# A change to a kernel

A Trainium2 kernel in raw Bass. Each change is traced through the code before it is run; then its result is given, and at the end why.

## The inputs

From the reference program:

~~~python
kernel_name = 'mk_conv_seq_d4_conv_nchw128_r2_a26876'
~~~

The reference program's inputs, by name, type and shape:

~~~text
x: float32 [4, 64, 32, 32]
L0_conv_w1: float32 [64, 64]
L0_conv_b1: float32 [64]
L0_conv_w2: float32 [64, 64]
L0_conv_b2: float32 [64]
L0_conv_w3: float32 [64, 64]
L0_conv_b3: float32 [64]
L0_conv_wd1: float32 [64, 64]
L0_conv_bd1: float32 [64]
L0_conv_wd2: float32 [64, 64]
L0_conv_bd2: float32 [64]
L0_conv_alpha: float32 []
L1_conv_w1: float32 [64, 64, 3, 3]
L1_conv_alpha1: float32 [1]
L1_conv_gamma1: float32 [64]
L1_conv_beta1: float32 [64]
L1_conv_w2: float32 [64, 64, 3, 3]
L1_conv_alpha2: float32 [1]
L1_conv_gamma2: float32 [64]
L1_conv_beta2: float32 [64]
L2_conv_w1: float32 [64, 64, 3, 3]
L2_conv_w2: float32 [64, 64, 3, 3]
L2_conv_gamma1: float32 [64]
L2_conv_beta1: float32 [64]
L2_conv_mean1: float32 [64]
L2_conv_var1: float32 [64]
L2_conv_gamma2: float32 [64]
L2_conv_beta2: float32 [64]
L2_conv_mean2: float32 [64]
L2_conv_var2: float32 [64]
L3_conv_w1: float32 [16, 64]
L3_conv_g1: float32 [16]
L3_conv_b1: float32 [16]
L3_conv_x_min: float32 [16, 4]
L3_conv_x_max: float32 [16, 4]
L3_conv_y_min: float32 [16, 4]
L3_conv_y_max: float32 [16, 4]
L3_conv_g2: float32 [64]
L3_conv_b2: float32 [64]
~~~

## The kernel

This version passes the check below. Parts that the changes do not touch are left out, as marked.

~~~python
from contextlib import ExitStack
import concourse.bass as bass
# ... lines 3 to 8 stand in the diff
NB, C, H, W = 4, 64, 32, 32
S2 = W // 2
# ... lines 11 to 18 stand in the diff
QN, QP = -4.0, 3.0
LEVELS = 15.0
LSQ_G = float((C * C * 9 * QP) ** -0.5)
(P_B1, P_B2, P_B3, P_BD1, P_BD2, P_ALPHA, P_LA, P_L1G, P_L1B, P_L2G, P_L2B, P_L2M, P_L2V, P_G1, P_BT1,
# ... lines 23 to 29 left out
WARM = 10
RELU_DVE = (0, 8)
DIRECT = 3
D_AFTER = 5
# ... lines 34 to 47 stand in the diff
    uses = [("C", 0), ("B", 0)]
    for b in range(NB):
        for t in range(JT):
            uses.append(("S", b * JT + t))
# ... lines 52 to 56 left out
def build(nc, x, wa, wconv, par, cst, out):
# ... lines 58 to 64 left out
    with ExitStack() as ctx:
        def sb(name, shape, dt=F32):
            return ctx.enter_context(nc.sbuf_tensor(name, [128] + shape, dt))
        def sem(name):
            return ctx.enter_context(nc.semaphore(name))
        def sems(name, n):
            return [sem(f"{name}{i}") for i in range(n)]
# ... lines 72 to 81 stand in the diff
        wraw = sb("wraw", [4, NA + NBW])
        wtmp = sb("wtmp", [2, NA + NBW])
        w1f = sb("w1f", [OC])
        w1p = sb("w1p", [3, OC], BF16)
# ... lines 86 to 118 left out
        def sa(name, shape, dt=F32):
            return att.enter_context(nc.sbuf_tensor(name, [128] + shape, dt))
# ... lines 121 to 151 left out
        y2 = sb("y2", [NB, HALF])
        y3 = sb("y3", [NB, HALF])
        tmp = sb("tmp", [2, HALF])
        tmpo = sb("tmpo", [2, HALF])
        x15 = sb("x15", [NB, HALF])
        q_in = sb("q_in", [2, HALF], BF16)
        xi = sb("xi", [NB, HALF], BF16)
        hs = sb("hs", [HALF])
        hblk = sb("hblk", [OC, 128])
        edge_buf = [rows_w[:].rearrange("q o n -> q (o n)")] + [box_t[:, i, :] for i in range(3)]
        xf, fo, ts = (box_t[:, i, :].rearrange("q (o n) -> q o n", o=OC) for i in range(3))
        ps = ctx.enter_context(nc.psum_tensor("ps", [128, 8, 512], F32))
        def slot(u):
# ... lines 165 to 182 stand in the diff
        c_hi, c_top, c_res, c_mid, c_lo = (sem(n) for n in ("c_hi", "c_top", "c_res", "c_mid", "c_lo"))
        par_in, wa_in, cst_in, wconv_in = (sem(n) for n in ("par_in", "wa_in", "cst_in", "wconv_in"))
        w_sum, w_fold, w_parts, biases = (sem(n) for n in ("w_sum", "w_fold", "w_parts", "biases"))
        warm_zero, w_half, first_ready, first_act, bhalf_ready = (sem(n) for n in (
            "warm_zero", "w_half", "first_ready", "first_act", "bhalf_ready"))
        wsrc_in, edge_sum, edge_clip = sem("wsrc_in"), sem("edge_sum"), sem("edge_clip")
        act_step, d_done = sem("act_step"), sem("d_done")
# ... lines 190 to 200 stand in the diff
        ev_var, ev_sqrt, ev_ready = sem("ev_var"), sem("ev_sqrt"), sem("ev_ready")
        bn_mv, bn_avg, bn_var, bn_sqrt, bn_ready = (sems(n, 2) for n in (
            "bn_mv", "bn_avg", "bn_var", "bn_sqrt", "bn_ready"))
        sum_ready = sem("sum_ready")
        q_relu, q_int, q_ready = sem("q_relu"), sem("q_int"), sem("q_ready")
        x15_ready, xi_ready = sem("x15_ready"), sem("xi_ready")
        h_raw, h_mv, h_avg, h_var, h_vavg, h_ve, h_sqrt, h_ab, h_ready = (sem(n) for n in (
            "h_raw", "h_mv", "h_avg", "h_var", "h_vavg", "h_ve", "h_sqrt", "h_ab", "h_ready"))
        tr_ready, hblk_act, hblk_dve = sem("tr_ready"), sem("hblk_act"), sem("hblk_dve")
        t_ready, ts_act, f_ready = sem("t_ready"), sem("ts_act"), sem("f_ready")
        xt_ready, xf_ready = sem("xt_ready"), sem("xf_ready")
        f_stat, f_avg, f_sqr, f_vavg, f_ve, f_sqrt, f_bias, f_scale, f_add, f_out = (sem(n) for n in (
            "f_stat", "f_avg", "f_sqr", "f_vavg", "f_ve", "f_sqrt", "f_bias", "f_scale", "f_add", "f_out"))
# ... lines 214 to 220 stand in the diff
            sp.dma_start(xd[0:64, 0, :], x[:, 0:HW]).then_inc(x_in[0], 16)
            sp.dma_start(xd[64:128, 0, :], x[:, 0:HW]).then_inc(x_in[0], 16)
            sp.dma_start(consts[:], cst).then_inc(cst_in, 16)
# ... lines 224 to 235 left out
        def _(pe):
            mm = nc.tensor.matmul
            pe.wait_ge(warm_zero, 1)
            for _ in range(WARM):
                mm(ps[:, 6, :], warm[:, 0:128], warm, start=True, stop=True)
            def project_first(kind):
                o = slot((kind, 0))
                w0 = 0 if kind == "B" else 128
                for h in range(2):
                    cols = slice(512 * h, 512 * h + 512)
                    mm(o[:, cols], whalf[:, w0:w0 + 128], xd[:, 0, cols], start=True, stop=True)\
                        .then_inc(first_ready, 1)
            def wait_slot(n):
                if n >= 3:
                    if n < 5:
                        pe.wait_ge(first_act, 2 * (n - 2))
                    elif uses[n - 3][0] == "D":
# ... lines 253 to 255 left out
            def project(n, kind, b):
# ... lines 257 to 260 left out
                elif b == 1:
# ... lines 262 to 264 left out
                if kind == "D":
                    if b == 0:
                        pe.wait_ge(w_half, 3)
                    for t in range(JT):
                        cols = slice(128 * t, 128 * t + 128)
                        v = o[:, 64 * t:64 * t + 64]
                        if b < PLAIN:
                            last = mm(v, xd[:, b, cols], whalf[:, 320:384], start=True, stop=True)
                            continue
                        mm(v, x12[:, b - PLAIN, cols], w11[:, 320:384], start=True, stop=False)
                        mm(v, x12[:, b - PLAIN, cols], w22[:, 320:384], start=False, stop=False)
                        last = mm(v, x13[:, b - PLAIN, cols], w31[:, 320:384], start=False, stop=True)
                    last.then_inc(d_ready, 1)
                    return
                w0 = 0 if kind == "B" else 128
                for h in range(2):
                    cols = slice(512 * h, 512 * h + 512)
                    if b < PLAIN:
                        last = mm(o[:, cols], whalf[:, w0:w0 + 128], xd[:, b, cols], start=True, stop=True)
                        continue
                    mm(o[:, cols], w11[:, w0:w0 + 128], x12[:, b - PLAIN, cols], start=True, stop=False)
                    mm(o[:, cols], w22[:, w0:w0 + 128], x12[:, b - PLAIN, cols], start=False, stop=False)
                    last = mm(o[:, cols], w31[:, w0:w0 + 128], x13[:, b - PLAIN, cols], start=False, stop=True)
                last.then_inc(bc_ready, 1)
            def scores(n, g):
# ... lines 290 to 293 left out
                elif g == DIRECT or t == 0:
# ... lines 295 to 297 left out
                if g < DIRECT:
                    for h in range(2):
                        cols = slice(512 * h, 512 * h + 512)
                        last = mm(slot(("S", g))[:, cols], bhalf[:, 128 * g:128 * g + 128], c32[:, cols],
                                  start=True, stop=True)
                    last.then_inc(s_ready, 1)
                    return
                o = slot(("S", g))
                j = slice(128 * t, 128 * t + 128)
                for w, m in ((b11, c12), (b22, c12), (b31, c13)):
                    for h in range(2):
                        last = mm(o[:, 512 * h:512 * h + 512], w[:, b % 2, j], m[:, b % 2, 512 * h:512 * h + 512],
                                  start=w is b11, stop=w is b31)
                last.then_inc(s_ready, 1)
            def values(g):
                b, t = divmod(g, JT)
                y = ps[:, 6 + b % 2, :]
                if t == 0:
# ... lines 316 to 319 left out
                    for n, (w, m) in enumerate(terms):
                        for p in range(2):
                            mm(y[64 * p:64 * p + 64, :], w[:, 256:320], m[:, 512 * p:512 * p + 512],
                               start=n == 0, stop=False)
                pe.wait_ge(dz_ready, g + 1)
                for p in range(2):
                    last = mm(y[64 * p:64 * p + 64, :], dz[:, g % 4, :], probs[:, g % 3, 512 * p:512 * p + 512],
                              start=False, stop=t == JT - 1)
                last.then_inc(pv_done, 1)
# ... lines 329 to 333 left out
            mm(ps[:, 7, 0:64], wsrc[0:64, 0:128], wsp[0:64, 256:320], start=True, stop=True)
            mm(ps[:, 7, 64:128], b3b[0:64, :], wsp[0:64, 256:320], start=True, stop=True).then_inc(w_fold, 1)
            for n, (kind, i) in enumerate(uses):
                if n < 2:
                    continue
                if kind == "S":
                    scores(n, i)
                    if i >= LAG:
# ... lines 342 to 379 stand in the diff
                pe.wait_ge(bn_mv[k], 1)
# ... lines 381 to 409 stand in the diff
                col = xi[:, b, :].rearrange("q (r s) -> q r s", s=S2)[:, :, s]
                pick = ident_bf[:].rearrange("q (p o x) -> q p o x", p=2, x=BOX)
                for x_ in range(BOX):
                    last = mm(ps[32 * x_:32 * x_ + 32, BANKS[1][b], 32 * s:32 * s + 32], col, pick[:, :, :, x_],
                              start=True, stop=True)
                return last
            def bottleneck(b):
                pe.wait_ge(xi_ready, b + 1)
                for i in range(3):
                    last = mm(ps[32 * b:32 * b + 32, H_BANK, :], wp[:, i, :], xi[:, b, :], start=i == 0, stop=i == 2)
                return last
            def residuals(b, h):
                for s in range(8 * h, 8 * h + 8):
# ... lines 423 to 431 stand in the diff
            keep_busy(5, BANKS[0][3])
            bottleneck(3).then_inc(h_raw, 1)
            residuals(1, 0)
            residuals(1, 1)
            pe.wait_ge(h_mv, 1)
            mm(ps[:, AVG_BANK, 0:2], consts[:, K_AVG8:K_AVG8 + 128], hmv[:], start=True, stop=True).then_inc(h_avg, 1)
            keep_busy(3, BANKS[0][3])
            pe.wait_ge(h_var, 1)
            mm(ps[:, HT_BANK, 0:1], consts[:, K_AVG8:K_AVG8 + 128], h_v[:], start=True, stop=True).then_inc(h_vavg, 1)
            residuals(2, 0)
            residuals(2, 1)
            keep_busy(3, BANKS[0][3])
            pe.wait_ge(h_ready, 1)
            for sq in range(4):
                cols = slice(128 * sq, 128 * sq + 128)
                last = mm(ps[:, HT_BANK, cols], hs[:, cols], consts[:, K_ID:K_ID + 128], start=True, stop=True)
            last.then_inc(tr_ready, 1)
            residuals(3, 0)
            residuals(3, 1)
            keep_busy(2, BANKS[0][3])
# ... lines 452 to 455 left out
            def box_rows(g):
                pe.wait_ge(xf_ready, g + 1)
                for o in range(4 * g, 4 * g + 4):
                    last = mm(ps[:, BANKS[1][g], 128 * (o % 4):128 * (o % 4) + 128], hblk[:, o, :], rows_w[:, o, :],
                              start=True, stop=True)
                last.then_inc(t_ready, 1)
            def box_columns(g):
                pe.wait_ge(ts_act, g + 1)
                for o in range(4 * g, 4 * g + 4):
                    for x_ in range(BOX):
                        last = mm(ps[32 * x_:32 * x_ + 32, BANKS[0][g], 128 * (o % 4):128 * (o % 4) + 128],
                                  ts[:, o, 32 * x_:32 * x_ + 32],
                                  cols_blk[:, BOX * o + x_].rearrange("q b j -> q (b j)"), start=True, stop=True)
                last.then_inc(f_ready, 1)
# ... lines 470 to 478 left out
            avg, means, variances = consts[:, K_AVGQ:K_AVGQ + 128], ps[:, BANKS[1][0], 0:OC], ps[:, BANKS[1][1], 0:OC]
            mm(means, avg, st2[:, :, 1], start=True, stop=False)
            mm(means, avg, st2[:, :, 4], start=False, stop=True).then_inc(f_avg, 1)
            mm(variances, avg, st2[:, :, 2], start=True, stop=False)
            mm(variances, avg, st2[:, :, 5], start=False, stop=False)
            pe.wait_ge(f_sqr, 1)
            mm(variances, avg, f_sq[:, :, 0], start=False, stop=False)
            mm(variances, avg, f_sq[:, :, 1], start=False, stop=True).then_inc(f_vavg, 1)
        @block.scalar
        def _(act):
# ... lines 489 to 491 left out
            def run(o, i, f, **kw):
                return nc.scalar.activation(o, i, f, **kw)
            def x_first(b):
                act.wait_ge(x_in[b], 32)
                run(x13[:, b - PLAIN, :], xd[:, b, :], ACT.Copy).then_inc(x_cast, 1)
            def first_out(kind, h):
                cols = slice(512 * h, 512 * h + 512)
                act.wait_ge(first_ready, 1 + h + 2 * (kind == "B"))
                o = slot((kind, 0))[:, cols]
                if kind == "C":
                    act.wait_ge(biases, 2)
                    run(c32[:, cols], o, ACT.Identity, bias=nb2[:], scale=-1.0).then_inc(first_act, 1)
                else:
                    run(b32[:, cols], o, ACT.Identity, bias=parm[:, P_B1:P_B1 + 1]).then_inc(first_act, 1)
            def b_out(b):
                act.wait_ge(b_res, b)
                act.wait_ge(bc_ready, 2 * b - 1)
                run(b32[:], slot(("B", b)), ACT.Identity, bias=parm[:, P_B1:P_B1 + 1]).then_inc(act_step, 1)
                act.wait_ge(act_step, act_after[("B", b)])
                run(b11[:, b % 2, :], b32[:], ACT.Copy).then_inc(b_hi, 1)
            def b_repeat(b):
                run(b31[64:128, b % 2, :], b32[64:128, :], ACT.Copy).then_inc(b_rep, 1)
            def c_out(b):
                act.wait_ge(c_res, b)
                act.wait_ge(bc_ready, 2 * b)
                run(c32[:], slot(("C", b)), ACT.Identity, bias=nb2[:], scale=-1.0).then_inc(act_step, 1)
            def c_repeat(b):
                act.wait_ge(act_step, act_after[("C", b)])
                run(c12[0:64, b % 2, :], c32[0:64, :], ACT.Copy).then_inc(c_top, 1)
            def exponentials(g):
                act.wait_ge(max_ready, g + 1)
                if g >= 3:
                    act.wait_ge(pv_done, g - 2)
# ... lines 525 to 531 stand in the diff
                image_out(0, b, ps[:, 6 + b % 2, :], ACT.Identity, bias=bd[:])
            act.wait_ge(warm_zero, 1)
            run(zsum[:, 0:1], warm[:, 0:1], ACT.Exp)
# ... lines 535 to 540 left out
            run(c12[0:64, 0, :], c32[0:64, :], ACT.Copy).then_inc(c_top, 1)
            run(b11[:, 0, :], b32[:], ACT.Copy).then_inc(b_hi, 1)
            run(b31[64:128, 0, :], b32[64:128, :], ACT.Copy).then_inc(b_rep, 1)
            for kind, i in uses:
# ... lines 545 to 560 left out
                if i == NB * JT - 3:
                    act.wait_ge(wconv_in, 16)
                    run(wraw[:, 2:4, 0:512], wraw[:, 2:4, 0:512], ACT.Tanh).then_inc(tanh_done, 1)
            block0_out(NB - 1)
            act.wait_ge(ev_var, 1)
            run(ev_rstd[:], ev_var_r[:], ACT.Sqrt).then_inc(ev_sqrt, 1)
            act.wait_ge(bn_var[0], 1)
            run(bn_rstd[:, 0:1], bn_recip[:, 0:1], ACT.Sqrt).then_inc(bn_sqrt[0], 1)
            act.wait_ge(bn_ready[0], 2)
            for b in range(NB):
                image_out(1, b, ps[:, BANKS[0][b], :], ACT.Relu, bias=bn_b[:, 0:1], scale=bn_a[:, 0:1])
            act.wait_ge(cols_ready, 1)
            for b in range(NB):
                run(cols_blk[:, :, b, :], box_t[:, 2, :].rearrange("q (k j) -> q k j", j=W), ACT.Copy,
                    scale=consts[:, K_MASK + b:K_MASK + b + 1]).then_inc(cols_placed, 1)
            act.wait_ge(bn_var[1], 1)
            run(bn_rstd[:, 1:2], bn_recip[:, 1:2], ACT.Sqrt).then_inc(bn_sqrt[1], 1)
            act.wait_ge(bn_ready[1], 2)
            act.wait_ge(ev_ready, 1)
            def inner(b):
                act.wait_ge(conv_done[2], b + 1)
# ... lines 582 to 602 stand in the diff
                    .then_inc(x15_ready, 1)
            outer_out(0)
            outer_out(1)
            outer_out(2)
            scaled(0)
            inner(0)
# ... lines 609 to 618 stand in the diff
                act.wait_ge(xt_ready, 2 * (b + 1))
                run(xf[:, :, 32 * b:32 * b + 32], ps[:, BANKS[1][b], :].rearrange("q (j o) -> q o j", o=OC), ACT.Copy,
                    scale=1.0 / LEVELS).then_inc(xf_ready, 1)
            def rows_out(g):
                act.wait_ge(t_ready, g + 1)
                run(ts[:, 4 * g:4 * g + 4, :].rearrange("q o n -> q (o n)"), ps[:, BANKS[1][g], :], ACT.Copy)\
# ... lines 625 to 628 left out
            run(h_rstd[:], h_recip[:], ACT.Sqrt).then_inc(h_sqrt, 1)
            act.wait_ge(h_ab, 2)
            run(hs[:].rearrange("q (s r) -> q r s", r=H), ps[:, H_BANK, :].rearrange("q (r s) -> q r s", s=S2),
                ACT.Relu, bias=h_b[:], scale=h_a[:]).then_inc(h_ready, 1)
            x_out(2)
            act.wait_ge(hblk_zero, 1)
            act.wait_ge(tr_ready, 1)
            for q in range(2):
                rows = slice(32 * q, 32 * q + 32)
                run(hblk[rows, :, rows], ps[rows, HT_BANK, :].rearrange("q (m o) -> q o m", o=OC), ACT.Copy)\
# ... lines 639 to 643 left out
            run(f_rstd[:], f_recip[:], ACT.Sqrt).then_inc(f_sqrt, 1)
            act.wait_ge(f_bias, 1)
            for o in range(OC):
                if o not in RELU_DVE:
                    act.wait_ge(f_add, o + 1)
                    run(fo[:, o, :], fo[:, o, :], ACT.Relu, bias=f_b[:, o:o + 1]).then_inc(f_out, 1)
        @block.vector
        def _(dve):
            V = nc.vector
            links = [0]
            def link(ins):
                links[0] += 1
# ... lines 656 to 670 stand in the diff
            V.tensor_scalar(nb2[:], parm[:, P_B2:P_B2 + 1], -1.0, None, ALU.mult).then_inc(biases, 1)
            V.tensor_tensor(bd[:], parm[:, P_BD1:P_BD1 + 1], parm[:, P_BD2:P_BD2 + 1], ALU.add).then_inc(biases, 1)
            V.tensor_copy(b3b, parm[:, P_B3:P_B3 + 1].to_broadcast([128, 128])).then_inc(w_sum, 1)
# ... lines 674 to 683 left out
            def weight_parts():
                dve.wait_ge(w_fold, 1)
                alpha = parm[:, P_ALPHA:P_ALPHA + 1]
                link(V.tensor_scalar(wsp[:, 320:384], ps[:, 7, 0:64], alpha, None, ALU.mult))
                link(V.tensor_scalar(brow[:], ps[:, 7, 64:128], alpha, None, ALU.mult))
# ... lines 689 to 691 left out
                link(V.tensor_tensor(wr[:], wsp[:], w11[:], ALU.subtract))
                V.tensor_copy(w22[:], wr[:]).then_inc(w_parts, 1)
                dve.wait_ge(w_parts, 2)
                V.tensor_tensor(w31[0:64, :], wr[0:64, :], w22[0:64, :], ALU.subtract).then_inc(w_parts, 1)
# ... lines 696 to 714 left out
            def normalise(g):
# ... lines 716 to 719 left out
                if t == 0:
                    dve.wait_ge(d_done, b + 1)
                if g >= 4:
# ... lines 723 to 755 stand in the diff
                link(V.tensor_tensor(lsq[:], la, lsq_t[:], ALU.subtract))
                link(V.tensor_tensor(lsq[:], lsq_t[:], lsq[:], ALU.add))
                link(V.reciprocal(lsq_r[:], lsq[:]))
# ... lines 759 to 762 left out
            def lsq_round(k):
                dve.wait_ge(wconv_in, 16)
                dve.wait_ge(wq_zero, 1)
                w = wtmp[:, k, :]
                link(V.tensor_scalar(w, wraw[:, k, :], lsq_r[:, k:k + 1], QP, ALU.mult, ALU.min))
                link(V.tensor_scalar(w, w, QN, MAGIC, ALU.max, ALU.add))
                V.tensor_scalar(wq[:, k, 0:3, :], w[:, 0:NA].rearrange("q (a n) -> q a n", n=128), MAGIC, None,
                                ALU.subtract).then_inc(wq_ready[k], 3)
# ... lines 771 to 777 stand in the diff
                    .then_inc(wmax_part, 1)
            def tanh_scale():
                dve.wait_ge(wmax_done, 1)
                link(V.tensor_scalar(wden[:], wmax_all[:], 2.0, None, ALU.mult))
                link(V.reciprocal(wden[:], wden[:]))
            def tanh_weights(k):
                n = NA + 128
                w = wtmp[:, k - 2, 0:n]
                dve.wait_ge(wq_ready[k - 2], 5)
                link(V.tensor_scalar(w, wraw[:, k, 0:n], wden[:, k - 2:k - 1], 0.5, ALU.mult, ALU.add))
                link(V.tensor_scalar(w, w, LEVELS, MAGIC, ALU.mult, ALU.add))
                V.tensor_scalar(wq[:, k, 0:3, :], w[:, 0:NA].rearrange("q (a n) -> q a n", n=128), MAGIC,
                                LEVELS / 2, ALU.subtract, ALU.subtract).then_inc(wq_ready[k], 3)
# ... lines 791 to 800 stand in the diff
                V.tensor_scalar(v, v, 0.0, 1.0, ALU.max, ALU.min).then_inc(edge_clip, 1)
            def half_of_b():
                dve.wait_ge(first_act, 3)
# ... lines 804 to 807 left out
            for kind, i in uses:
# ... lines 809 to 828 left out
                if b + 2 < NB:
                    if t == (5 if b == 0 else 0):
                        x_top_copy(b + 2)
# ... lines 832 to 843 stand in the diff
                    lsq_round(0)
                if i == 16:
                    lsq_side(0)
                if i == 25:
                    lsq_round(1)
                if i == 26:
                    lsq_side(1)
# ... lines 851 to 861 stand in the diff
                c = slice(k, k + 1)
                avg = ps[:, BANKS[1 - k][0], 0:2]
                V.bn_aggr(mv[:, k, :], st[:, k].rearrange("q b n -> q (b n)")).then_inc(bn_mv[k], 1)
                dve.wait_ge(bn_avg[k], 1)
                dve.wait_ge(bn_mv[k], 1)
                link(V.tensor_tensor(bn_dev[:, c], mv[:, k, 0:1], avg[:, 0:1], ALU.subtract))
# ... lines 868 to 876 left out
            def inner_normalisation():
# ... lines 878 to 881 left out
                link(V.tensor_tensor(ev_add[:], eb, ev_shift[:], ALU.subtract))
                link(V.tensor_scalar(ev_bias[:], ev_add[:], LEVELS, None, ALU.mult))
                link(V.tensor_scalar(ev_scale[:, 0:1], ev_gain[:, 0:1], 2.0, None, ALU.mult))
                V.tensor_scalar(ev_scale[:, 1:2], ev_gain[:, 1:2], 2.0 / LEVELS, None, ALU.mult).then_inc(ev_ready, 1)
                dve.wait_ge(ev_ready, 1)
            def link_stats(k, b):
                dve.wait_ge(conv_done[k], b + 1)
                link(V.bn_stats(st[:, k, b, :], ps[:, BANKS[k][b], :]))
            for b in range(NB - 1):
                link_stats(0, b)
            inner_normalisation()
# ... lines 893 to 911 stand in the diff
                    dve.wait_ge(gen[2], b - 1)
                V.scalar_tensor_tensor(tmp[:, b % 2, :], ps[:, BANKS[1][b], :], bn_a[:, 1:2], y1[:, b, :],
                                       ALU.mult, ALU.add).then_inc(sum_ready, 1)
            def round_inner(b):
                v = tmp[:, b % 2, :]
# ... lines 917 to 927 stand in the diff
                dve.wait_ge(x15_ready, b + 1)
                link(V.scalar_tensor_tensor(v, ps[:, BANKS[1][b], :], ev_scale[:, 1:2], x15[:, b, :],
# ... lines 930 to 947 stand in the diff
            outer(1)
            round_inner(3)
            outer(2)
            outer(3)
            dve.wait_ge(h_raw, 1)
            link(V.bn_stats(hst[:], ps[:, H_BANK, :]))
# ... lines 954 to 956 left out
            link(V.tensor_tensor(h_dev[:], hmv[:, 0:1], ps[:, AVG_BANK, 0:1], ALU.subtract))
            V.scalar_tensor_tensor(h_v[:], h_dev[:], h_dev[:], hmv[:, 1:2], ALU.mult, ALU.add).then_inc(h_var, 1)
            link(V.tensor_scalar(h_gain[:], parm[:, P_G1:P_G1 + 1], 1.0 / LEVELS, None, ALU.mult))
            link(V.scalar_tensor_tensor(h_mg[:], ps[:, AVG_BANK, 0:1], -1.0, h_gain[:], ALU.mult, ALU.mult))
            dve.wait_ge(h_vavg, 1)
            link(V.tensor_scalar(h_ve_t[:], ps[:, HT_BANK, 0:1], LEVELS ** -2, EPS, ALU.mult, ALU.add))
# ... lines 963 to 967 left out
            dve.wait_ge(hblk_zero, 1)
            dve.wait_ge(tr_ready, 1)
            for q in range(2, 4):
                rows = slice(32 * q, 32 * q + 32)
                V.tensor_copy(hblk[rows, :, rows], ps[rows, HT_BANK, :].rearrange("q (m o) -> q o m", o=OC))\
                    .then_inc(hblk_dve, 1)
            for o in range(OC):
                if o % 4 == 0:
                    dve.wait_ge(f_ready, o // 4 + 1)
                last = V.bn_stats(st2[:, o, :], ps[:, BANKS[0][o // 4], 128 * (o % 4):128 * (o % 4) + 128])
            last.then_inc(f_stat, 1)
            dve.wait_ge(f_avg, 1)
            dve.wait_ge(f_stat, 1)
            link(V.tensor_copy(f_mean[:], ps[:, BANKS[1][0], 0:OC]))
            link(V.tensor_tensor(f_dev[:], st2[:, :, 1:5:3], f_mean[:].unsqueeze(2).to_broadcast([128, OC, 2]),
                                 ALU.subtract))
# ... lines 984 to 986 left out
            link(V.tensor_scalar(f_v[:], ps[:, BANKS[1][1], 0:OC], 1.0 / 64, EPS, ALU.mult, ALU.add))
# ... lines 988 to 993 left out
            for o in range(OC):
                V.scalar_tensor_tensor(fo[:, o, :], ps[:, BANKS[0][o // 4], 128 * (o % 4):128 * (o % 4) + 128],
# ... lines 996 to 1004 left out
        def _(pool):
            G = nc.gpsimd
            links = [0]
            def link(ins):
# ... lines 1009 to 1015 stand in the diff
            pool.wait_ge(id_ready, 1)
            def x_residual(b):
                pool.wait_ge(x_cast, b - PLAIN + 1)
                G.tensor_tensor(rx[64:128, :], xd[64:128, b, :], x13[64:128, b - PLAIN, :], ALU.subtract)\
                    .then_inc(x_res, 1)
                pool.wait_ge(x_res, b - PLAIN + 1)
            def x_third(b):
                pool.wait_ge(x_mid, b - PLAIN + 1)
                G.tensor_tensor(x13[64:128, b - PLAIN, :], rx[64:128, :], x12[64:128, b - PLAIN, :], ALU.subtract)\
                    .then_inc(x_parts, 1)
                pool.wait_ge(x_parts, b - PLAIN + 1)
            def b_residual(b):
                pool.wait_ge(b_hi, b + 1)
                G.tensor_tensor(rb[:], b32[:], b11[:, b % 2, :], ALU.subtract).then_inc(b_res, 1)
                pool.wait_ge(b_res, b + 1)
            def b_third(b):
                pool.wait_ge(b_mid, b + 1)
                G.tensor_tensor(b31[0:64, b % 2, :], rb[0:64, :], b22[0:64, b % 2, :], ALU.subtract)\
                    .then_inc(b_lo, 1)
                pool.wait_ge(b_lo, b + 1)
            def c_residual(b):
                pool.wait_ge(c_hi, b + 1)
                G.tensor_tensor(rc[64:128, :], c32[64:128, :], c13[64:128, b % 2, :], ALU.subtract)\
                    .then_inc(c_res, 1)
                pool.wait_ge(c_res, b + 1)
            def c_third(b):
                pool.wait_ge(c_mid, b + 1)
# ... lines 1043 to 1058 stand in the diff
                                consts[:, table:table + W].unsqueeze(1).to_broadcast([128, C, W]), ALU.add)\
                    .then_inc(edge_sum, 1)
                pool.wait_ge(edge_sum, i + 1)
# ... lines 1062 to 1067 left out
            link(G.memset(wp[:], 0.0))
            link(G.tensor_copy(w1p[:, 0, :], w1))
            link(G.tensor_tensor(w1f[:], w1, w1p[:, 0, :], ALU.subtract))
            link(G.tensor_copy(w1p[:, 1, :], w1f[:]))
            link(G.tensor_tensor(w1p[:, 2, :], w1f[:], w1p[:, 1, :], ALU.subtract))
            link(G.tensor_copy(wp[0:64, :, 0:OC], w1p[0:64]))
            G.tensor_copy(wp[64:128, :, OC:2 * OC], w1p[64:128]).then_inc(wp_ready, 1)
# ... lines 1075 to 1080 left out
            x_third(2)
            x_residual(3)
            b_residual(2)
            x_third(3)
# ... lines 1085 to 1102 stand in the diff
            pool.wait_ge(edge_clip, 2)
            G.tensor_tensor(edge_buf[0], edge_buf[0], edge_buf[1], ALU.subtract).then_inc(rows_ready, 1)
            pool.wait_ge(rows_ready, 1)
            pool.wait_ge(edge_clip, 4)
            G.tensor_tensor(edge_buf[3], edge_buf[2], edge_buf[3], ALU.subtract).then_inc(cols_ready, 1)
            pool.wait_ge(cols_ready, 1)
# ... lines 1109 to 1117 stand in the diff
    q = np.arange(128)
    k[:, K_ID:K_ID + 128] = np.eye(128)
    k[:, K_AVG2:K_AVG2 + 128] = (q[:, None] % 64 == q[None] % 64) / 2
    k[:, K_AVG8:K_AVG8 + 128] = (q[:, None] % 16 == q[None] % 16) / 8
# ... lines 1122 to 1131 left out
def kernel(**inputs):
# ... lines 1133 to 1136 left out
    x = a["x"].reshape(NB, C, H, S2, 2).transpose(1, 0, 4, 2, 3).reshape(C, NB * HW)
# ... lines 1138 to 1142 left out
    def taps(w, picks):
        t = w.transpose(1, 2, 3, 0)
        return np.concatenate([np.concatenate([t[:, kh, kw, :] for kh, kw in picks[p]], axis=1) for p in range(2)])
    col = {(0, 0): 1, (1, 0): 2, (0, 1): 0, (1, 1): 1}
    main = [[(kh, col[i, o]) for kh in range(3) for o in range(2)] for i in range(2)]
    side1 = [[(kh, 2) for kh in range(3)], [(kh, 0) for kh in range(3)]]
    side2 = [[(0, 2), (1, 2), (2, 2)], [(1, 0), (2, 0), (0, 0)]]
    wconv = np.concatenate([taps(a[n], [m + s for m, s in zip(main, side)]) for n, side in (
# ... lines 1151 to 1172 left out
    got = r.results[0]["out"].reshape(BOX, H, OC, NB, W)
    return np.ascontiguousarray(got.transpose(3, 2, 0, 1, 4)).reshape(NB, C, H, W)
~~~

## The check

Each version is built for the chip and then run in the instruction-level simulator with its race detector on. The run must end, and the outputs must be finite and agree with the reference within bounds. A version can fail by a data race, a semaphore race, a deadlock, NaN or inf, wrong values, a read of memory that it has not written, or a refusal by the build. The simulator fills memory that was never written with NaN and refuses most reads of bytes that still belong to an earlier tile.

## Change 1, to the kernel above

~~~diff
--- before.py
+++ after.py
@@ -3,6 +3,7 @@
 from concourse import mybir
 F32 = mybir.dt.float32
 BF16 = mybir.dt.bfloat16
+F32R = mybir.dt.float32r
 ALU = mybir.AluOpType
 ACT = mybir.ActivationFunctionType
 AX = mybir.AxisListType
@@ -11,8 +12,8 @@
 HW = H * W
 HALF = H * S2
 JT = HW // 128
-RP = H + 2
-PAD = RP * S2
+PITCH = S2 + 1
+PAD = 1 + (H + 2) * PITCH + 1
 OC, BOX = 16, 4
 EPS = 1e-5
 MAGIC = 12582912.0
@@ -34,14 +35,10 @@
 PLAIN = 2
 H_BANK, HT_BANK, AVG_BANK = 6, 4, 5
 BANKS = ((6, 4, 5, 0), (7, 1, 2, 3))
-ORDER_1 = ((0, 0), (1, 0), (0, 1), (1, 1), (0, 2), (2, 0), (2, 1), (1, 2), (3, 0), (3, 1), (2, 2), (3, 2))
-ORDER_2 = ((2, 0, 0), (2, 0, 1), (2, 1, 0), (2, 0, 2), (2, 1, 1), (2, 2, 0), (2, 2, 1), (2, 1, 2), (2, 3, 0),
-           (3, 0, 0), (2, 2, 2), (2, 3, 1), (3, 1, 0), (2, 3, 2))
+PAIRS = ((0, 1), (2, 3))
 LAG = 2
 def c_after(b):
     return DIRECT if b == 0 else 2
-def gpsimd_sides(k, b):
-    return (k == 0 and b < NB - 1) or (k == 2 and b < 2)
 def b_after(b):
     return 1 if b == 0 else 0
 def attention_uses():
@@ -72,10 +69,9 @@
         parm = sb("parm", [P_COLS])
         consts = sb("consts", [K_COLS])
         ident_bf = sb("ident_bf", [128], BF16)
-        wq = sb("wq", [4, 6, 128], BF16)
-        parts = sb("parts", [3, NB, 2, PAD], BF16)
-        wside = sb("wside", [3, 3, 2, 64], BF16)
-        res = sb("res", [2, HALF])
+        wq = sb("wq", [4, 6, 128], F32R)
+        img = sb("img", [2, NB, PAD], F32R)
+        spin = sb("spin", [512], BF16)
         y1 = sb("y1", [NB, HALF])
         box_t = sb("box_t", [3, C * H])
         rows_w = sb("rows_w", [OC, BOX * H])
@@ -165,18 +161,11 @@
             n = slot_of[u]
             return ps[:, 2 * n:2 * n + 2, :].rearrange("q a n -> q (a n)")
         y_of = (y1, y2, y3)
-        def main(i, b):
-            return parts[:, i, b, 0, S2:S2 + HALF]
-        def side(i, b, half, skew):
-            place = 2 if i == 2 else half
-            q = slice(64 * half, 64 * half + 64)
-            to_q = slice(64 * (1 - half), 64 * (1 - half) + 64) if i == 1 else q
-            first = 0 if (skew and half) else S2
-            o = parts[to_q, place, b, 1, first:first + HALF].rearrange("q (r s) -> q r s", s=S2)
-            to, of = (slice(1, S2), slice(0, S2 - 1)) if half else (slice(0, S2 - 1), slice(1, S2))
-            def moved(t):
-                return t[q].rearrange("q (r s) -> q r s", s=S2)[:, :, of]
-            return o[:, :, to], moved
+        def image(part, b, kh=1, ds=0, q=slice(0, 128)):
+            first = 1 + PITCH * kh + ds
+            return img[q, part, b, first:first + H * PITCH].rearrange("q (r s) -> q r s", s=PITCH)[:, :, 0:S2]
+        def as_rows(t):
+            return t.rearrange("q (r s) -> q r s", s=S2)
         x_in = sems("x_in", NB)
         x_cast, x_top, x_res, x_mid, x_parts = (sem(n) for n in ("x_cast", "x_top", "x_res", "x_mid", "x_parts"))
         b_hi, b_res, b_mid, b_lo, b_rep = (sem(n) for n in ("b_hi", "b_res", "b_mid", "b_lo", "b_rep"))
@@ -190,11 +179,10 @@
         bc_ready, d_ready, s_ready = sem("bc_ready"), sem("d_ready"), sem("s_ready")
         max_ready, rz_ready, dz_ready, pv_done = sem("max_ready"), sem("rz_ready"), sem("dz_ready"), sem("pv_done")
         gen = sems("gen", 3)
-        main_done, side_done, r_done = sems("main_done", 3), sems("side_done", 3), sem("r_done")
+        hi_done, lo_done = sem("hi_done"), sem("lo_done")
         conv_done = sems("conv_done", 4)
         wq_ready = sems("wq_ready", 4)
-        wq_zero, borders_zero, skew_zero, hblk_zero = (sem(n) for n in (
-            "wq_zero", "borders_zero", "skew_zero", "hblk_zero"))
+        wq_zero, borders_zero, hblk_zero = (sem(n) for n in ("wq_zero", "borders_zero", "hblk_zero"))
         tanh_done, wmax_part, wmax_done = sem("tanh_done"), sem("wmax_part"), sem("wmax_done")
         rows_ready, cols_ready, cols_placed = sem("rows_ready"), sem("cols_ready"), sem("cols_placed")
         wp_ready, id_ready = sem("wp_ready"), sem("id_ready")
@@ -214,7 +202,7 @@
         chain = sem("dve_chain")
         pchain = sem("pool_chain")
         stored, f_out_dve = sem("stored"), sem("f_out_dve")
-        warm = main(0, 0)
+        warm = spin[:]
         block = ctx.enter_context(nc.Block())
         @block.sync
         def _(sp):
@@ -342,38 +330,35 @@
                         values(i - LAG)
                 else:
                     project(n, kind, i)
-            def convolve(k, b, i):
-                bank = ps[:, BANKS[k % 2][b], :]
-                nbw = 3 if k < 2 else 2
-                last_part = 2 if k < 3 else 0
-                n = NB * k + b
+            def main_taps(k, b, part):
                 if k == 3:
-                    pe.wait_ge(q_ready, 3 * (b + 1))
+                    pe.wait_ge(q_ready, b + 1)
                 else:
-                    pe.wait_ge(main_done[i], n + 1)
+                    pe.wait_ge((hi_done, lo_done)[part], NB * k + b + 1)
                 for kh in range(3):
-                    mm(bank, wq[:, k, kh, :], parts[:, i, b, 0, S2 * kh:S2 * kh + HALF],
-                       start=i == 0 and kh == 0, stop=False)
-                if i == 1:
-                    pe.wait_ge(side_done[0], 2 * (n + 1))
-                    pe.wait_ge(side_done[1], 2 * (n + 1))
-                    for kh in range(nbw):
-                        for half in range(2):
-                            o = slice(64 * (1 - half), 64 * (1 - half) + 64)
-                            mm(bank[o], wside[:, k, kh, half, :], parts[:, half, b, 1, S2 * kh:S2 * kh + HALF],
-                               start=False, stop=False)
-                elif i == last_part:
-                    if k < 3:
-                        pe.wait_ge(side_done[2], 2 * (n + 1))
-                    for kh in range(nbw):
-                        last = mm(bank, wq[:, k, 3 + kh, :], parts[:, 2, b, 1, S2 * kh:S2 * kh + HALF],
-                                  start=False, stop=kh == nbw - 1)
-                if i == last_part:
-                    last.then_inc(conv_done[k], 1)
+                    mm(ps[:, BANKS[k % 2][b], :], wq[:, k, kh, :], image(part, b, kh),
+                       start=part == 0 and kh == 0, stop=False)
+            def side_taps(k, pair, part):
+                n, down, last = (3, 0, part == 1) if k < 2 else (2, 1, part == 1 or k == 3)
+                for a in range(n):
+                    for even, odd in (pair, pair[::-1]):
+                        stop = last and a == n - 1 and odd == pair[0]
+                        o = mm(ps[:, BANKS[k % 2][odd], :], wq[64:128, k, 3 + a, :],
+                               image(part, odd, a + down, -1, slice(64, 128)), start=False, stop=stop)
+                        e = mm(ps[:, BANKS[k % 2][even], :], wq[0:64, k, 3 + a, :],
+                               image(part, even, a, 1, slice(0, 64)), start=False, stop=stop)
+                if last:
+                    o.then_inc(conv_done[k], 1)
+                    e.then_inc(conv_done[k], 1)
+            def convolve(k, pair):
+                for part in range(2):
+                    for b in pair:
+                        main_taps(k, b, part)
+                for part in range(2):
+                    side_taps(k, pair, part)
             def keep_busy(n, bank):
                 for _ in range(n):
-                    mm(ps[:, bank, :], ident_bf[:], wq[:, 0, 0:4, :].rearrange("q a n -> q (a n)"),
-                       start=True, stop=True)
+                    mm(ps[:, bank, :], ident_bf[:], spin[:], start=True, stop=True)
             def average(k):
                 spare = BANKS[1 - k][3]
                 keep_busy(4, spare)
@@ -381,29 +366,37 @@
                 mm(ps[:, BANKS[1 - k][0], 0:2], consts[:, K_AVG2:K_AVG2 + 128], mv[:, k, :],
                    start=True, stop=True).then_inc(bn_avg[k], 1)
                 keep_busy((9, 15)[k], spare)
-            pe.wait_ge(wq_ready[0], 9)
-            pe.wait_ge(borders_zero, 1)
+            pe.wait_ge(wq_ready[0], 5)
+            pe.wait_ge(borders_zero, 3)
             pe.wait_ge(id_ready, 1)
             pe.wait_ge(gen[0], NB - 1)
-            convolve(0, 0, 0)
-            convolve(0, 0, 1)
+            main_taps(0, 0, 0)
             values(NB * JT - 2)
-            convolve(0, 0, 2)
+            main_taps(0, 0, 1)
             values(NB * JT - 1)
             pe.wait_ge(act_step, act_after[("S", NB * JT - 1)])
-            for b in range(1, NB):
-                for i in range(3):
-                    convolve(0, b, i)
+            main_taps(0, 1, 0)
+            main_taps(0, 1, 1)
+            side_taps(0, PAIRS[0], 0)
+            side_taps(0, PAIRS[0], 1)
+            main_taps(0, 2, 0)
+            main_taps(0, 2, 1)
+            main_taps(0, 3, 0)
+            main_taps(0, 3, 1)
+            side_taps(0, PAIRS[1], 0)
+            side_taps(0, PAIRS[1], 1)
             average(0)
-            pe.wait_ge(wq_ready[1], 9)
-            for b, i in ORDER_1:
-                convolve(1, b, i)
+            pe.wait_ge(wq_ready[1], 5)
+            convolve(1, PAIRS[0])
+            convolve(1, PAIRS[1])
             average(1)
-            pe.wait_ge(wq_ready[2], 11)
+            pe.wait_ge(wq_ready[2], 7)
+            convolve(2, PAIRS[0])
+            convolve(2, PAIRS[1])
             pe.wait_ge(wq_ready[3], 7)
-            pe.wait_ge(skew_zero, 2)
-            for k, b, i in ORDER_2:
-                convolve(k, b, i)
+            main_taps(3, 0, 0)
+            main_taps(3, 1, 0)
+            side_taps(3, PAIRS[0], 0)
             pe.wait_ge(wp_ready, 1)
             pe.wait_ge(id_ready, 1)
             def residual(b, s):
@@ -423,9 +416,10 @@
                     last = residual(b, s)
                 last.then_inc(xt_ready, 1)
             bottleneck(0)
-            convolve(3, 2, 0)
+            main_taps(3, 2, 0)
             residuals(0, 0)
-            convolve(3, 3, 0)
+            main_taps(3, 3, 0)
+            side_taps(3, PAIRS[1], 0)
             residuals(0, 1)
             bottleneck(1)
             bottleneck(2)
@@ -525,7 +519,7 @@
                 run(probs[:, g % 3, :], slot(("S", g)), ACT.Exp, bias=nmax[:, g:g + 1], scale=-1.0,
                     accum_out=zsum[:, g:g + 1]).then_inc(act_step, 1)
             def image_out(k, b, src, func, **kw):
-                run(main(0, b), src, func, **kw).then_inc(main_done[0], 1)
+                run(image(0, b), as_rows(src), func, **kw).then_inc(hi_done, 1)
                 run(y_of[k][:, b, :], src, func, **kw).then_inc(gen[k], 1)
             def block0_out(b):
                 act.wait_ge(pv_done, JT * (b + 1))
@@ -582,21 +576,12 @@
                 if b < 2:
                     act.wait_ge(gen[2], b + 3)
                 else:
-                    act.wait_ge(q_ready, 3 * (b - 1))
+                    act.wait_ge(q_ready, b - 1)
                 run(tmp[:, b % 2, :], ps[:, BANKS[0][b], :], ACT.Relu, bias=ev_bias[:, 0:1], scale=ev_scale[:, 0:1])\
                     .then_inc(q_relu, 1)
             def outer_out(b):
                 act.wait_ge(sum_ready, b + 1)
                 image_out(2, b, tmp[:, b % 2, :], ACT.Relu, bias=bn_b[:, 1:2])
-                act.wait_ge(main_done[0], 2 * NB + b + 1)
-                for half in range(2):
-                    o, moved = side(0, b, half, True)
-                    run(o, moved(main(0, b)), ACT.Copy).then_inc(side_done[0], 1)
-            def third_sides(b):
-                act.wait_ge(main_done[2], 2 * NB + b + 1)
-                for half in range(2):
-                    o, moved = side(2, b, half, True)
-                    run(o, moved(main(2, b)), ACT.Copy).then_inc(side_done[2], 1)
             def scaled(b):
                 act.wait_ge(gen[2], b + 1)
                 run(x15[:, b, :], y3[:, b, :], ACT.Identity, bias=ev_bias[:, 1:2], scale=LEVELS)\
@@ -609,10 +594,8 @@
             outer_out(3)
             scaled(1)
             scaled(2)
-            third_sides(2)
             inner(1)
             scaled(3)
-            third_sides(3)
             inner(2)
             inner(3)
             def x_out(b):
@@ -656,15 +639,11 @@
                 ins.then_inc(chain, 1)
                 dve.wait_ge(chain, links[0])
             V.memset(warm, 0.0).then_inc(warm_zero, 1)
-            images = parts[:].rearrange("q i b a n -> q (i b a) n")
-            shadows = parts[:, :, :, 1, :].rearrange("q i b (r s) -> q i b r s", s=S2)
-            dve.wait_ge(warm_zero, 1)
-            link(V.memset(images[:, :, 0:S2], 0.0))
-            link(V.memset(images[:, :, PAD - S2:PAD], 0.0))
-            link(V.memset(shadows[:, 0, :, :, S2 - 1], 0.0))
-            link(V.memset(shadows[:, 1, :, :, 0], 0.0))
-            link(V.memset(shadows[0:64, 2, :, :, S2 - 1], 0.0))
-            V.memset(shadows[64:128, 2, :, :, 0], 0.0).then_inc(borders_zero, 1)
+            images = img[:].rearrange("q i b n -> q (i b) n").bitcast(F32)
+            V.memset(images[:, :, 0:1 + PITCH], 0.0).then_inc(borders_zero, 1)
+            V.memset(images[:, :, PAD - 1 - PITCH:PAD], 0.0).then_inc(borders_zero, 1)
+            V.memset(images[:, :, 2 * PITCH:2 * PITCH + H * PITCH].rearrange("q i (r s) -> q i r s", s=PITCH)[:, :, :, 0], 0.0)\
+                .then_inc(borders_zero, 1)
             dve.wait_ge(wa_in, 16)
             V.tensor_scalar(whalf[:, 0:256], wsp[:, 0:256], 0.5, None, ALU.mult).then_inc(w_half, 1)
             dve.wait_ge(par_in, 16)
@@ -723,33 +702,16 @@
                     dve.wait_ge(pv_done, g - 3)
                 V.tensor_scalar(dz[:, g % 4, :], d32[:, b % 2, t, :], rz[:, g:g + 1], None, ALU.mult)\
                     .then_inc(dz_ready, 1)
-            def side_copies(k, b, i):
-                dve.wait_ge(main_done[i], NB * k + b + 1)
-                for half in range(2):
-                    o, moved = side(i, b, half, k == 2)
-                    V.tensor_copy(o, moved(main(i, b))).then_inc(side_done[i], 1)
-            def split_residual(k, b):
-                n = NB * k + b
-                dve.wait_ge(main_done[0], n + 1)
+            def low_part(k, b):
+                dve.wait_ge(hi_done, NB * k + b + 1)
                 dve.wait_ge(gen[k], b + 1)
-                if n >= 2:
-                    dve.wait_ge(side_done[2], 2 * (n - 1))
-                V.tensor_tensor(res[:, b % 2, :], y_of[k][:, b, :], main(0, b), ALU.subtract).then_inc(r_done, 1)
-            def split_second(k, b):
-                dve.wait_ge(r_done, NB * k + b + 1)
-                V.tensor_copy(main(1, b), res[:, b % 2, :]).then_inc(main_done[1], 1)
-                side_copies(k, b, 1)
+                V.tensor_tensor(image(1, b), as_rows(y_of[k][:, b, :]), image(0, b).bitcast(F32), ALU.subtract)\
+                    .then_inc(lo_done, 1)
             def place_b(k, src, nbw):
                 for half in range(2):
                     q = slice(64 * half, 64 * half + 64)
                     o = slice(64 * (1 - half), 64 * (1 - half) + 64)
                     yield wq[q, k, 3:3 + nbw, o], src[q, NA:NA + 64 * nbw].rearrange("q (a n) -> q a n", n=64)
-            def side_weights(k):
-                dve.wait_ge(wq_ready[k], 5)
-                for half in range(2):
-                    q, o = slice(64 * half, 64 * half + 64), slice(64 * (1 - half), 64 * (1 - half) + 64)
-                    for to in (q, o):
-                        V.tensor_copy(wside[to, k, :, half, :], wq[q, k, 3:6, o]).then_inc(wq_ready[k], 1)
             def lsq_scales():
                 la = parm[:, P_LA:P_LA + 2]
                 link(V.tensor_scalar(lsq_t[:], la, LSQ_G, None, ALU.mult))
@@ -771,7 +733,6 @@
             def lsq_side(k):
                 for o, i in place_b(k, wtmp[:, k, :], 3):
                     V.tensor_scalar(o, i, MAGIC, None, ALU.subtract).then_inc(wq_ready[k], 1)
-                side_weights(k)
             def tanh_max():
                 dve.wait_ge(tanh_done, 1)
                 V.tensor_reduce(wmax[:], wraw[:, 2:4, 0:NA], AX.X, ALU.max, apply_absolute_value=True)\
@@ -791,10 +752,8 @@
                 for o, i in place_b(k, w, 2):
                     V.tensor_scalar(o, i, MAGIC, LEVELS / 2, ALU.subtract, ALU.subtract).then_inc(wq_ready[k], 1)
                 dve.wait_ge(wq_ready[k], 5)
-                V.memset(wq[0:64, k, 0, 64:128], 0.0).then_inc(wq_ready[k], 1)
-                V.memset(wq[64:128, k, 2, 0:64], 0.0).then_inc(wq_ready[k], 1)
-                if k == 2:
-                    side_weights(k)
+                V.memset(wq[0:64, k, 0, 64:128].bitcast(F32), 0.0).then_inc(wq_ready[k], 1)
+                V.memset(wq[64:128, k, 2, 0:64].bitcast(F32), 0.0).then_inc(wq_ready[k], 1)
             def clip_edges(i):
                 v = edge_buf[i]
                 dve.wait_ge(edge_sum, i + 1)
@@ -832,12 +791,8 @@
                     elif t == (6 if b == 0 else 1):
                         x_middle(b + 2)
                 if b >= 1:
-                    if t == 5:
-                        side_copies(0, b - 1, 0)
-                    elif t == 6:
-                        split_residual(0, b - 1)
-                    elif t == 7:
-                        split_second(0, b - 1)
+                    if t == 6:
+                        low_part(0, b - 1)
                 if i == 8:
                     lsq_scales()
                 if i == 16:
@@ -851,11 +806,8 @@
                 if i >= NB * JT - 4:
                     clip_edges(i - (NB * JT - 4))
             normalise(NB * JT - 1)
-            side_copies(0, NB - 1, 0)
-            split_residual(0, NB - 1)
-            split_second(0, NB - 1)
+            low_part(0, NB - 1)
             tanh_max()
-            side_copies(0, NB - 1, 2)
             tanh_scale()
             tanh_weights(2)
             def normalisation(k):
@@ -893,19 +845,12 @@
             link_stats(0, 3)
             normalisation(0)
             for b in range(NB):
-                side_copies(1, b, 0)
-                split_residual(1, b)
-                split_second(1, b)
-                if b:
-                    side_copies(1, b - 1, 2)
-            side_copies(1, NB - 1, 2)
+                low_part(1, b)
             tanh_weights(3)
             link_stats(1, 0)
             link_stats(1, 1)
             link_stats(1, 2)
             link_stats(1, 3)
-            V.memset(shadows[:, 1, :, RP - 2, :], 0.0).then_inc(skew_zero, 1)
-            V.memset(shadows[64:128, 2, :, RP - 2, :], 0.0).then_inc(skew_zero, 1)
             normalisation(1)
             def add_residual(b):
                 if b >= 2:
@@ -917,11 +862,7 @@
                 dve.wait_ge(q_relu, b + 1)
                 V.tensor_scalar(q_in[:, b % 2, :], v, MAGIC, MAGIC, ALU.add, ALU.subtract).then_inc(q_int, 1)
                 dve.wait_ge(q_int, b + 1)
-                v = q_in[:, b % 2, :]
-                V.tensor_scalar(main(0, b), v, LEVELS, None, ALU.min).then_inc(q_ready, 1)
-                for half in range(2):
-                    o, moved = side(2, b, half, True)
-                    V.tensor_scalar(o, moved(v), LEVELS, None, ALU.min).then_inc(q_ready, 1)
+                V.tensor_scalar(image(0, b), as_rows(q_in[:, b % 2, :]), LEVELS, None, ALU.min).then_inc(q_ready, 1)
             def outer(b):
                 v = tmpo[:, b % 2, :]
                 dve.wait_ge(conv_done[3], b + 1)
@@ -930,18 +871,15 @@
                                             ALU.mult, ALU.add))
                 link(V.tensor_scalar(xi[:, b, :], v, MAGIC, MAGIC, ALU.add, ALU.subtract))
                 V.tensor_scalar(xi[:, b, :], xi[:, b, :], 0.0, LEVELS, ALU.max, ALU.min).then_inc(xi_ready, 1)
-            def split_two(b):
-                split_residual(2, b)
-                split_second(2, b)
             add_residual(0)
             add_residual(1)
-            split_two(0)
+            low_part(2, 0)
             add_residual(2)
-            split_two(1)
+            low_part(2, 1)
             add_residual(3)
-            split_two(2)
+            low_part(2, 2)
             round_inner(0)
-            split_two(3)
+            low_part(2, 3)
             round_inner(1)
             outer(0)
             round_inner(2)
@@ -1009,7 +947,7 @@
                 links[0] += 1
                 ins.then_inc(pchain, 1)
                 pool.wait_ge(pchain, links[0])
-            G.memset(wq[:], 0.0).then_inc(wq_zero, 1)
+            G.memset(wq[:].bitcast(F32), 0.0).then_inc(wq_zero, 1)
             pool.wait_ge(wq_zero, 1)
             pool.wait_ge(cst_in, 16)
             G.tensor_copy(ident_bf[:], consts[:, K_ID:K_ID + 128]).then_inc(id_ready, 1)
@@ -1043,16 +981,6 @@
                 G.tensor_tensor(c13[64:128, b % 2, :], rc[64:128, :], c12[64:128, b % 2, :], ALU.subtract)\
                     .then_inc(c_lo, 1)
                 pool.wait_ge(c_lo, b + 1)
-            def third_part(k, b):
-                n = NB * k + b
-                pool.wait_ge(main_done[1], n + 1)
-                G.tensor_tensor(main(2, b), res[:, b % 2, :], main(1, b), ALU.subtract).then_inc(main_done[2], 1)
-                pool.wait_ge(main_done[2], n + 1)
-                for half in range(2 if gpsimd_sides(k, b) else 0):
-                    o, moved = side(2, b, half, k == 2)
-                    G.tensor_tensor(o, moved(res[:, b % 2, :]), moved(main(1, b)), ALU.subtract)\
-                        .then_inc(side_done[2], 1)
-                    pool.wait_ge(side_done[2], 2 * n + 1 + half)
             def edge(i, offset, table):
                 G.tensor_tensor(edge_buf[i].rearrange("q (k j) -> q k j", j=W),
                                 parm[:, offset:offset + C].unsqueeze(2).to_broadcast([128, C, W]),
@@ -1085,18 +1013,14 @@
             b_third(2)
             c_residual(2)
             c_third(2)
-            third_part(0, 0)
             b_residual(3)
             b_third(3)
             c_residual(3)
             c_third(3)
-            third_part(0, 1)
             edge(0, P_XMAX, K_IR1)
             edge(1, P_XMIN, K_IR)
             edge(2, P_YMAX, K_JW1)
             edge(3, P_YMIN, K_JW)
-            third_part(0, 2)
-            third_part(0, 3)
             pool.wait_ge(wmax_part, 1)
             G.partition_all_reduce(wmax_all[:], wmax[:], 128, bass.bass_isa.ReduceOp.max).then_inc(wmax_done, 1)
             pool.wait_ge(wmax_done, 1)
@@ -1109,9 +1033,6 @@
             pool.wait_ge(pv_done, NB * JT)
             G.memset(hblk[:], 0.0).then_inc(hblk_zero, 1)
             pool.wait_ge(hblk_zero, 1)
-            for k in (1, 2):
-                for b in range(NB):
-                    third_part(k, b)
 def constants():
     import numpy as np
     k = np.zeros((128, K_COLS), np.float32)
~~~

### Trace

1. Hunks in order.
- `F32R` added; `RP` removed; `PITCH = 17`, `PAD = 1 + 34*17 + 1 = 580`.
- `ORDER_1`, `ORDER_2`, `gpsimd_sides` removed; `PAIRS` added.
- `wq` becomes float32r; `img [2,4,580]` float32r and `spin` replace `parts`, `wside`, `res`.
- `image`, `as_rows` replace `main`, `side`.
- `hi_done`, `lo_done` replace `main_done`, `side_done`, `r_done`; `skew_zero` removed; `warm = spin`.
- PE: `main_taps`, `side_taps`, `convolve` on `BANKS`; new counts for `wq_ready`, `borders_zero`, `q_ready`.
- ACT: `image_out` writes `image(0,b)`; side copies removed.
- DVE: three border memsets through `bitcast(F32)`; `low_part`; `side_weights` removed; `round_inner` writes one image.
- Pool: `wq` memset through `bitcast(F32)`; `third_part` removed.

2. Layout of `img`. With `kh=1, ds=0`, `first = 18`; row r occupies 18+17r..33+17r, the last row 545..560. Memsets cover 0..17, 562..579 and 34+17r for r=0..31, that is 34..561; the slice end 34+544 = 578 is inside 580. Are all read bytes written? `kh=0, ds=1`: first 2, row 0 is 2..17, zero. `kh=1, ds=-1`: first 17, row 0 reads 17..32; row 1 starts at pad 34. `kh=2, ds=1`: first 36, slice end 580, last row reads 563..578, zero. `kh=2, ds=0`: last row 562..577. Every address is a border, a pad or interior. `borders_zero` reaches 3 and PE waits for 3.

3. Leftover names. `RP`, `shadows`, `main`, `res`, `wside` appear only in removed lines among those printed. `spin` is written by `V.memset(warm, 0.0)`, and PE waits `warm_zero` before the warm-up and so before `keep_busy`. Space per partition: removed 27200... recomputed, old `PAD = 34*16 = 544`, `parts` 3·4·2·544·2 = 26112 B, `wside` 2304, `res` 4096, `wq` 6144: 38656 B. New: `wq` 12288, `img` 18560, `spin` 1024: 31872 B. The total shrinks.

4. Border memsets against image writers. The first `image_out` follows `act.wait_ge(pv_done, ...)`, and touches interior bytes only; memsets touch disjoint bytes. The three memsets are mutually disjoint (561 against 562). No overlap to order.

5. `wq_ready` counts. k=0,1: 3 from `lsq_round` plus 2 from `lsq_side` = 5; PE waits 5, `tanh_weights` waits 5 before overwriting `wtmp`. k=2,3: 3+2+2 = 7; PE waits 7. All are final values. `lsq_side` reads `w` after the last `link` in `lsq_round`, so that read is ordered.

6. `hi_done`, `lo_done`. One increment per image from one engine each: `hi_done` 1..12 from ACT, `lo_done` 1..12 from DVE, waits `NB*k+b+1`. `q_ready` gets one per `round_inner`; waits `b+1` on PE and `b-1` in `inner` match.

7. `conv_done`. Each `side_taps` with `last` posts two increments, on the final `o` and `e`. For pair (0,1) the loop runs (even 0, odd 1) then (even 1, odd 0); the final `o` writes bank of image 0, the final `e` bank of image 1. The Trainium skill, "TensorE: Matmul & The Clock Gate", states matmuls complete in program order, so count 1 covers every write to image 0's bank, including the earlier `e` of the first round; count 2 covers image 1. `stop` is true for both last writes. Totals are 4 per k. Waits `b+1` name the right images.

8. Row tiles. `o` uses rows 64:128, `e` rows 0:64: different row tiles. The Trainium skill, "PSUM — Partial Sum Buffer", warns that different row tiles must not write one bank at once. Sequence for k=0, pair (0,1), banks 6 and 4, a=0: o→4 (tile hi), e→6 (tile lo), o→6 (hi), e→4 (lo); a=1: o→4 (hi). Does `e→6` from the low tile overlap `o→6` from the high tile? They are consecutive instructions, both writing all 128 partitions of bank 6, with no semaphore between them. Different row groups run concurrently, starting about 4 ns apart, and `o→6` needs only its own tile free of `o→4`, which ends before `e→6` ends. So the tail of `e→6` can overlap the head of `o→6`; the same holds for `e→4` followed by `o→4`. The pairing separates the two matmuls inside a round but not across rounds. Queue order is the only ordering, and that page asks software to synchronise such writes. This is a possible bank conflict on every `side_taps` call. The passing code used full 128-row operands throughout the convolution.

9. Write-after-read on `img`. k=1 `image_out(1,b)` follows `bn_ready[0]`, which follows stats of all four `conv_done[0]` and all `low_part(0,·)` on DVE; ordered. k=2 follows `sum_ready`, after `normalisation(1)`; ordered likewise, and `low_part(1,b)` completion is implied through `lo_done` and `conv_done[1]`. `round_inner(b)` overwrites `image(0,b)` after `q_relu`, which follows `conv_done[2] >= b+1`. Image b is read only by matmuls into bank b, so step 7 covers it. `low_part(2,b)`'s read is done, since PE waited `lo_done`.

10. Bank reuse. `main_taps(0,1,·)` into bank 4 follows the `act_step` wait; bank 6 follows `gen[0] >= 3`. k=3 banks `BANKS[1][b]`: `add_residual(b)` read them before `round_inner(b)`, ordered by `sum_ready`, ACT, `q_relu`. Deadlock: PE needs all `lo_done` 9..12 before `conv_done[2]` 3; DVE runs `round_inner(0)` before `low_part(2,3)`; it needs `inner(0)`, which needs `conv_done[2] >= 1` (pair 0, available) and `gen[2] >= 3`; ACT issues `inner(0)` before `outer_out(3)`, `add_residual(3)` is earlier on DVE. Then `outer(0)` needs `conv_done[3]` 1, needing `q_ready` 2 from `round_inner(1)`, issued earlier. `outer(1)` precedes `round_inner(3)`, needing only count 2. PE: `residuals(0,0)` precedes `main_taps(3,3)` and needs `xi` 0 only. No cycle.

11. Values. k<2: half 0 side taps kw=2 read the even plane shifted +1 into output half 1; half 1 kw=0 shifted −1; consistent with `side1`. k≥2: `side2` odd picks kh 1,2, matched by `a + down`; even kh 0,1 by `a`. The remaining even (2,2) and odd (0,0) taps are dropped as before with `nbw = 2`. Integer levels up to 15 and the hi/lo split keep precision.

12. Operand legality. float32r buffers are written partly through float32 views (memsets) and consumed by float32r matmuls; the strided moving operand is [rows,32,16], 512 outputs. Half-row float32r matmuls at partition 64 are new. On whether the build accepts these, the Trainium skill does not say, beyond float32r matmuls running on trn2.

13. Weighing. Counts, borders, cycles and values close. The one fault shown by printed lines is step 8: consecutive `e` then `o` from different row tiles into one bank with no wait. A build refusal over float32r is possible but rests on no printed rule. The forecast is a PSUM bank conflict in the first `side_taps(0, PAIRS[0], 0)`, with a real chance that the detector treats one engine's queue as ordered.

Verdict before the run: it fails with a data race (chance of passing: 42 in 100).

### Result

The version failed with a data race.

~~~text
PsumBankConflict: PSUM bank conflict (core 0): PE WRITE(ps) and the earlier PE WRITE(ps) both use PSUM bank 6, partitions 0-31, and nothing orders them: the earlier instruction is PE instruction #382 and engine PE is only synchronized with PE instructions through #362. PSUM collision: two Tensor Engine matmuls from different row tiles (stationary operands at SBUF partitions 0 and 64, tiling mode 64x128) write the same PSUM bank quadrant (partitions 0-127 and 0-127) without ordering. The PE array runs different row tiles of one tiling mode concurrently; on trn2 this is NRT error 1004 (PSUM_COLLISION) at 4 or more fp32 columns per matmul and silently wrong sums at 1-2 columns.
Prior Instruction I-590 :  PE Matmult out=[dt.float32@ps_set+3072:[[4096, 128], [1, 512]]] in=[dt.float32r@img_set+2:[[4640, 64], [17, 32], [1, 16]], dt.float32r@wq_set+384:[[3072, 64], [1, 128]]] start_tensor_calc=False stop_tensor_calc=False tile_size=(64, 128) tile_position=(0, 0) 
Current Instruction I-591 :  PE Matmult out=[dt.float32@ps_set+3072:[[4096, 128], [1, 512]]] in=[dt.float32r@img_set+296960:[[4640, 64], [17, 32], [1, 16]], dt.float32r@wq_set+196992:[[3072, 64], [1, 128]]] start_tensor_calc=False stop_tensor_calc=False tile_size=(64, 128) tile_position=(64, 0) 
~~~

## Trying a fix

Step 8 found it: I-590 is the `e` at `tile_position=(0, 0)`, I-591 the next `o` at `(64, 0)`, both on bank 6, with PE synchronized only through #362. A repair needs one row tile per bank per round and a completion wait at each handover, including between parts.

~~~diff
--- before.py
+++ after.py
@@ -180,5 +180,5 @@
         max_ready, rz_ready, dz_ready, pv_done = sem("max_ready"), sem("rz_ready"), sem("dz_ready"), sem("pv_done")
         gen = sems("gen", 3)
-        hi_done, lo_done = sem("hi_done"), sem("lo_done")
+        hi_done, lo_done, tile_done = sem("hi_done"), sem("lo_done"), sem("tile_done")
         conv_done = sems("conv_done", 4)
         wq_ready = sems("wq_ready", 4)
@@ -339,16 +339,21 @@
                     mm(ps[:, BANKS[k % 2][b], :], wq[:, k, kh, :], image(part, b, kh),
                        start=part == 0 and kh == 0, stop=False)
+            turns = [0]
             def side_taps(k, pair, part):
                 n, down, last = (3, 0, part == 1) if k < 2 else (2, 1, part == 1 or k == 3)
-                for a in range(n):
-                    for even, odd in (pair, pair[::-1]):
-                        stop = last and a == n - 1 and odd == pair[0]
+                for even, odd in (pair, pair[::-1]):
+                    final = last and odd == pair[0]
+                    for a in range(n):
+                        stop = final and a == n - 1
                         o = mm(ps[:, BANKS[k % 2][odd], :], wq[64:128, k, 3 + a, :],
                                image(part, odd, a + down, -1, slice(64, 128)), start=False, stop=stop)
                         e = mm(ps[:, BANKS[k % 2][even], :], wq[0:64, k, 3 + a, :],
                                image(part, even, a, 1, slice(0, 64)), start=False, stop=stop)
-                if last:
-                    o.then_inc(conv_done[k], 1)
-                    e.then_inc(conv_done[k], 1)
+                    done = conv_done[k] if final else tile_done
+                    o.then_inc(done, 1)
+                    e.then_inc(done, 1)
+                    if not final:
+                        turns[0] += 2
+                        pe.wait_ge(tile_done, turns[0])
             def convolve(k, pair):
                 for part in range(2):
~~~

Within a round each bank now takes one row tile, and `tile_done` orders both tiles before the banks swap, also between parts 0 and 1. The waits count every earlier increment, 40 in all, so none can deadlock. The final `o` still completes the first image and the final `e` the second. The remaining risks are a semaphore race if the two `conv_done` increments count as unordered, and float32r values that the first fault hid. Chance of passing: 66 in 100.

The patched version passed the check.

The pass confirms the cause. Neither the semaphore race on `conv_done` nor a hidden float32r fault showed; the patched version was not run on a chip. It cures the fault: each bank's last matmuls complete before the other row tile takes it. It gives up overlap at the 20 waits on `tile_done`, but the two tiles still share each round. Starting part 1 in part 0's last pairing would need fewer waits. What the try says a repair needs is one way, not the only one: matmuls with 128-row operands, as before the change, need no such wait.

## Why change 1 failed

The deciding rule is in the Trainium skill, "PSUM — Partial Sum Buffer": different row tiles must not write one bank at once, and software must synchronise them. Before the change the convolution matmuls took 128-row operands, so no two row tiles met. Increments on the matmuls fire at completion, so waiting on them is a cure. On a chip, with 512 fp32 columns per matmul, the page gives error 1004 where the writes overlap.

The trace in hindsight. Step 8 decided it: it named the pair in the message. Step 3 is false about `main`: the printed `kernel()` still has a local list of that name, unrelated to the removed function, so nothing follows from the slip. The result settles step 12, since the build accepted the float32r operands, and step 13's doubt, since the detector does not take PE queue order as ordering across row tiles. Step 9's order for `image_out(1,b)` rested on left-out lines of `normalisation`; step 11's hi/lo precision was a guess, and the patched version keeps those lines and passes. Step 7's two increments of `conv_done` passed too. No second fault showed.

To carry over. When a change slices matmul operands into row tiles, such as partitions `0:64` and `64:128`, list bank, output quadrants and row tile for each matmul in issue order across loop rounds. Wherever a quadrant of a bank passes from one row tile to another of the same tiling mode, look for an explicit PE drain or a PE wait that follows the earlier matmul's completion. An increment on that matmul, or on a later matmul issued before the wait, serves.
